# A change to a kernel

A Trainium2 kernel in raw Bass. Each change is traced through the code before it is run; then its result is given, and at the end why.

## The inputs

From the reference program:

~~~python
kernel_name = 'mk_seq_preln_d2_jaxref_r8_1d0784'
~~~

The reference program's inputs, by name, type and shape:

~~~text
L0_attn_x: float32 [2, 1024, 128]
L0_attn_Wq: float32 [128, 128]
L0_attn_Wk: float32 [128, 128]
L0_attn_Wv: float32 [128, 128]
L0_attn_Wo: float32 [128, 128]
L0_attn_W_gamma: float32 [16]
L0_attn_b_gamma: float32 [16]
L0_attn_W_lambda: float32 [16]
L0_attn_b_lambda: float32 [16]
L0_ffn_router_w: float32 [16, 128]
L0_ffn_bias: float32 [16]
L0_ffn_gate_w: float32 [16, 128, 128]
L0_ffn_up_w: float32 [16, 128, 128]
L0_ffn_down_w: float32 [16, 128, 128]
L0_ffn_sh_gate_w: float32 [128, 256]
L0_ffn_sh_up_w: float32 [128, 256]
L0_ffn_sh_down_w: float32 [256, 128]
L1_attn_A: float32 [128, 128]
L1_attn_B: float32 [128, 128]
L1_attn_C: float32 [128, 128]
L1_attn_gamma: float32 [128]
L1_attn_beta: float32 [128]
L1_ffn_q_w: float32 [128, 128]
L1_ffn_q_b: float32 [128]
L1_ffn_k_w: float32 [128, 64]
L1_ffn_k_b: float32 [64]
L1_ffn_v_w: float32 [128, 64]
L1_ffn_v_b: float32 [64]
L1_ffn_o_w: float32 [128, 128]
L1_ffn_o_b: float32 [128]
L1_ffn_router_w: float32 [128, 8]
L1_ffn_router_b: float32 [8]
L1_ffn_w1: float32 [8, 128, 256]
L1_ffn_b1: float32 [8, 256]
L1_ffn_w2: float32 [8, 256, 128]
L1_ffn_b2: float32 [8, 128]
~~~

## The kernel

This version passes the check below. Parts that the changes do not touch are left out, as marked.

~~~python
from contextlib import ExitStack
import concourse.bass as bass
from concourse import mybir
F32 = mybir.dt.float32
I32 = mybir.dt.int32
F16 = mybir.dt.float16
BF16 = mybir.dt.bfloat16
ALU = mybir.AluOpType
ACT = mybir.ActivationFunctionType
AX = mybir.AxisListType.X
B, T, D = 2, 1024, 128
P = 128
NT = B * T // P
TB = T // P
CH = 512
# ... lines 16 to 22 stand in the diff
HG = 4
NHG = H3 // HG
LN_EPS = 1e-5
ZSCALE = 64.0
RSQRT_SEED = float(0x5F3759DF)
class Chain:
    def __init__(self, eng, sem, base=0):
        self.eng, self.sem, self.base, self.n = eng, sem, base, 0
    def __call__(self, ins):
        self.n += 1
        ins.then_inc(self.sem, 1)
        self.eng.wait_ge(self.sem, self.base + self.n)
        return ins
# ... lines 36 to 40 left out
        link(nc.vector.scalar_tensor_tensor(out=t, in0=x, scalar=-0.5, in1=t, op0=ALU.mult, op1=ALU.mult))
        link(nc.vector.scalar_tensor_tensor(out=y, in0=t, scalar=1.5, in1=y, op0=ALU.add, op1=ALU.mult))
def ln_moments(nc, link, stats, small):
    mean, rstd, dif, cv = (small[:, k, :] for k in range(4))
    nc.vector.tensor_tensor(dif, stats[:, :, 1], stats[:, :, 4], ALU.subtract)
    nc.vector.tensor_tensor(mean, stats[:, :, 1], stats[:, :, 4], ALU.add)
    link(nc.vector.tensor_tensor(cv, stats[:, :, 2], stats[:, :, 5], ALU.add))
    nc.vector.tensor_scalar(mean, mean, 0.5, None, ALU.mult)
    nc.vector.tensor_scalar(cv, cv, 1.0 / D, LN_EPS, ALU.mult, ALU.add)
    link(nc.vector.tensor_tensor(dif, dif, dif, ALU.mult))
    link(nc.vector.scalar_tensor_tensor(out=cv, in0=dif, scalar=0.25, in1=cv, op0=ALU.mult, op1=ALU.add))
    rsqrt(nc, link, rstd, cv, dif)
def layer_norm(nc, link, dst, src, stats, small, done, n=NT):
    for i in range(n):
        ins = nc.vector.bn_stats(stats[:, i, :], src[:, i, :])
    link(ins)
    ln_moments(nc, link, stats, small)
# ... lines 58 to 63 stand in the diff
        def sb(name, shape, dt=F32):
            return ctx.enter_context(nc.sbuf_tensor(name, shape, dt))
        def sem(name):
            return ctx.enter_context(nc.semaphore(name))
        banks = ctx.enter_context(nc.psum_tensor("banks", [P, 8, 512], F32))
        ps = [banks[:, i, :] for i in range(8)]
        m = {
            "x": sb("x", [P, NT, D]), "xn": sb("xn", [P, NT, D]), "xT": sb("xT", [P, B * T]),
            "stats": sb("stats", [P, NT, 6]), "small": sb("small", [P, 4, NT]),
            "ident": sb("ident", [P, P]), "banks": banks,
        }
# ... lines 75 to 86 stand in the diff
        stored = sem("stored")
        with nc.Block() as block:
            @block.sync
            def _(sp):
                o = out.rearrange("b (i p) d -> p (b i) d", p=P)
                for c in range(NC):
                    sp.dma_start(o[:, 4 * c:4 * c + 4, :], m["x"][:, 4 * c:4 * c + 4, :]).then_inc(stored, 16)
                sp.wait_ge(stored, 16 * NC)
def scoped(nc, own):
    def sb(name, shape, dt=F32):
        return own.enter_context(nc.sbuf_tensor(name, shape, dt))
    def sem(name):
        return own.enter_context(nc.semaphore(name))
    return sb, sem
def gated_recurrence(nc, own, a, m, g, ps):
    sb, sem = scoped(nc, own)
    x, xn, xT, stats, small, ident = (m[k] for k in ("x", "xn", "xT", "stats", "small", "ident"))
# ... lines 104 to 106 left out
    par = sb("par", [P, 4, H1])
# ... lines 108 to 117 left out
    S = sb("S", [P, 2, T])
    qS = sb("qS", [P, 2, T])
    ld_w, ld_p, ld_o = sem("a_ld_w"), sem("a_ld_p"), sem("a_ld_o")
    dve, xn_done, xT_ps, xT_done = sem("a_dve"), sem("a_xn"), sem("a_xT_ps"), sem("a_xT")
    rep, proj, proj_out, kt_ps, ksq_done, s_done = (sem("a_" + n) for n in
                                                     ("rep", "proj", "proj_out", "kt", "ksq", "s"))
    z_done, th_done, gate_done, exp_ps, rho_out, u_done = (sem("a_" + n) for n in
                                                          ("z", "th", "gate", "exp", "rho", "u"))
    rho_spread, g_spread = sem("a_rho_spread"), sem("a_g_spread")
    k_ps, w_done, S_done, qS_done, o_ps = (sem("a_" + n) for n in ("kps", "w", "S", "qS", "o"))
    def spread(gate):
        return gate.rearrange("p i (h o) -> p (i h) o", o=1).broadcast_to([P, NT * H1, DK])
    with nc.Block() as block:
        @block.sync
        def _(sp):
            xin = a["x"].rearrange("b (i p) d -> p (b i) d", p=P)
            for c in range(NC):
                sp.dma_start(x[:, 4 * c:4 * c + 4, :], xin[:, 4 * c:4 * c + 4, :]).then_inc(g["ld_x"][c], 16)
# ... lines 136 to 182 left out
        def _(pe):
# ... lines 184 to 200 left out
            for c in range(NC):
# ... lines 202 to 207 left out
                for k in range(2):
                    for i in range(4):
                        mm = nc.tensor.transpose(ps[2 * (c % 2) + k][:, P * i:P * i + P],
# ... lines 211 to 217 left out
            def key_column(n):
                if n >= 2:
                    pe.wait_ge(w_done, n - 1)
                for h in range(2):
                    c = T * (n // DK) + CH * h
                    mm = nc.tensor.matmul(ps[2 * (n % 2) + h][:], wk_rep[:, n % DK, :], xT[:, c:c + CH],
# ... lines 224 to 226 left out
            for n in range(B * DK):
# ... lines 228 to 231 left out
                for i in range(TB):
                    mm = nc.tensor.matmul(ps[4 + 2 * b + i // 4][:, P * (i % 4):P * (i % 4) + P],
# ... lines 234 to 237 left out
        def _(ve):
# ... lines 239 to 258 left out
            for k in range(2):
                link(nc.vector.tensor_tensor(gat[:, k], s1[:], bc(2 * k), ALU.mult))
                ins = nc.vector.tensor_tensor(gat[:, k], gat[:, k], bc(2 * k + 1), ALU.add)
                if k == 0:
                    link(ins)
            ins.then_inc(z_done, 1)
            ve.wait_ge(th_done, 1)
# ... lines 266 to 272 left out
            for c in range(NC):
                ve.wait_ge(exp_ps, 2 * c + 2)
                cols = slice(CH * c, CH * c + CH)
                nc.vector.tensor_tensor(uT[:, cols], vT[:, cols], ps[2 * (c % 2) + 1][:], ALU.mult).then_inc(u_done, 1)
            ve.wait_ge(u_done, NC)
            ve.wait_ge(rho_out, NC)
            for n in range(B * DK):
                b = n // DK
                ve.wait_ge(k_ps, n + 1)
                for h in range(2):
                    ins = nc.vector.tensor_tensor(w[:, n % 2, CH * h:CH * h + CH],
                                                  uT[:, T * b + CH * h:T * b + CH * h + CH],
                                                  ps[2 * (n % 2) + h][:], ALU.mult)
                ins.then_inc(w_done, 1)
# ... lines 287 to 289 left out
                nc.vector.tensor_tensor_scan(S[:, n % 2, :], rhoE[:, T * b:T * b + T], w[:, n % 2, :], 0.0,
                                             ALU.mult, ALU.add).then_inc(S_done, 1)
            for b in range(B):
                ve.wait_ge(o_ps, DK * (b + 1))
                for h in range(2):
                    i = TB * b + 4 * h
                    xs = x[:, i:i + 4, :].rearrange("p i d -> p (i d)")
                    nc.vector.tensor_tensor(xs, xs, ps[4 + 2 * b + h][:], ALU.add)
def turn_tiles(nc, eng, ps, src, ident, ready, turned, first=0):
    for i in range(first, first + NT):
        eng.wait_ge(ready, i + 1)
        nc.tensor.transpose(ps[i // 4][:, P * (i % 4):P * (i % 4) + P], src[:, i, :], ident[:]).then_inc(turned, 1)
# ... lines 302 to 308 stand in the diff
    low_g = sb("b_low_g", [P, NG, NG])
    sc = sb("b_sc", [P, NT, E0])
    s = sb("b_s", [P, NT, E0])
    gs = sb("b_gs", [P, 6, NT, NG])
# ... lines 313 to 327 stand in the diff
            sp.dma_start(rw[:], a["router0"]).then_inc(ld_c, 16)
            sp.dma_start(bias[:], a["bias0"].rearrange("(o e) -> o e", o=1).broadcast_to([P, E0])).then_inc(ld_c, 16)
            sp.dma_start(low_e[:].rearrange("p i j -> p (i j)"),
# ... lines 331 to 344 stand in the diff
                act.wait_ge(xT_ps, 4 * c + 4)
                nc.scalar.copy(xT[:, CH * c:CH * c + CH], ps[c][:]).then_inc(xT_done, 1)
            act.wait_ge(logit, 1)
# ... lines 348 to 358 stand in the diff
            pe.wait_ge(ld_c, 64)
            pe.wait_ge(xT_done, NC)
            for i in range(NT):
# ... lines 362 to 393 stand in the diff
            nc.vector.memset(tot[:], 0.0).then_inc(hu_done, 2)
            nc.vector.memset(rk[:], 0.0).then_inc(acc_done, 2)
            layer_norm(nc, link, xn, x, stats, small, xn_done)
            ve.wait_ge(esig, 1)
            flat = lambda t: t.rearrange("p i e -> p (i e)")
            link(nc.vector.tensor_scalar(flat(sc[:]), flat(sc[:]), 1.0, None, ALU.add))
            link(nc.vector.reciprocal(flat(sc[:]), flat(sc[:])))
            link(nc.vector.tensor_tensor(s[:], sc[:], bias[:].rearrange("p (o e) -> p o e", o=1).broadcast_to([P, NT, E0]),
# ... lines 402 to 415 left out
            link(nc.vector.tensor_tensor(s_g, s_g, keep_e, ALU.mult))
            link(nc.vector.tensor_scalar(flat(keep), flat(keep), 1.0, None, ALU.subtract))
            link(nc.vector.tensor_tensor(s_g, s_g, keep_e, ALU.add))
            ranks(nc, link, rk[:], s[:], rank, low_e, E0)
            link(nc.vector.tensor_scalar(flat(rk[:]), flat(rk[:]), float(K0), None, ALU.is_lt))
            link(nc.vector.tensor_tensor(sc[:], sc[:], rk[:], ALU.mult))
            link(nc.vector.tensor_reduce(tot[:], sc[:], AX, ALU.add))
# ... lines 423 to 454 stand in the diff
    other = val.rearrange("p t (o j) -> p t o j", o=1).broadcast_to([P, NT, n, n])
    own = val.rearrange("p t (i o) -> p t i o", o=1).broadcast_to([P, NT, n, n])
    lower = low[:].rearrange("p (o i) j -> p o (i j)", o=1).broadcast_to([P, NT, n * n])
    nc.vector.tensor_tensor(gt, other, own, ALU.is_gt)
    link(nc.vector.tensor_tensor(eq, other, own, ALU.is_equal))
    link(nc.vector.tensor_tensor(scratch[:, 1, :, 0:n * n], scratch[:, 1, :, 0:n * n], lower, ALU.mult))
    link(nc.vector.tensor_tensor(gt, gt, eq, ALU.add))
    link(nc.vector.tensor_reduce(out, gt, AX, ALU.add))
# ... lines 463 to 470 stand in the diff
    gb = sb("c_gb", [P, 2, D])
    h1 = sb("c_h1", [P, RING, B], F16)
# ... lines 473 to 557 stand in the diff
            link(ins)
            ln_moments(nc, link, stats, small)
            for i in range(NT):
                ins = nc.vector.tensor_scalar(xn[:, i, :], ps[i // 4][:, P * (i % 4):P * (i % 4) + P],
                                              small[:, 0, i:i + 1], small[:, 1, i:i + 1], ALU.subtract, ALU.mult)
            link(ins)
            whole = lambda k: gb[:, k, :].rearrange("p (o e) -> p o e", o=1).broadcast_to([P, NT, D])
# ... lines 565 to 567 left out
def attention_experts(nc, own, a, m, g, ps):
    sb, sem = scoped(nc, own)
# ... lines 570 to 576 left out
GROUPS = B * NHG
UNITS = HG * TB
AHEAD = 4
PIECES = 4
PIECE = T // PIECES
TURN_AT = 6
MAX_AT = UNITS - 2
READ = 2 * PIECES
# ... lines 585 to 593 left out
def attention(nc, own, a, m, g, ps, mla):
    sb, sem = scoped(nc, own)
    x, xn, xT, stats, small, ident = (m[k] for k in ("x", "xn", "xT", "stats", "small", "ident"))
# ... lines 597 to 621 left out
    ld_c, dve, xn_done, xT_ps, xT_done = (sem("d_" + n) for n in ("ldc", "dve", "xn", "xT_ps", "xT"))
    qk_ps, qk_done, split, v_ps, v_done, hs_in = (sem("d_" + n) for n in ("qk_ps", "qk", "split", "v_ps", "v", "hs"))
    r_ps, r_out, km_done, qh_done, vs_done = (sem("d_" + n) for n in ("r_ps", "r_out", "km", "qh", "vs"))
    s_ps, s_max, m_done, qm_ps, qm_out = (sem("d_" + n) for n in ("s_ps", "smax", "m", "qm_ps", "qm_out"))
    e_ps, e_done, pv, ot_done, ot_ps, ao_done = (sem("d_" + n) for n in ("e_ps", "e", "pv", "ot", "ot_ps", "ao"))
# ... lines 627 to 640 left out
    with nc.Block() as block:
# ... lines 642 to 701 left out
        def _(pool):
# ... lines 703 to 705 left out
            nc.gpsimd.tensor_tensor(x[:], x[:], xn[:], ALU.add).then_inc(hs_in, 1)
            def one_head_rows(dst, side, n, done):
                for hh in range(HG):
                    src = rows[:, side, bass.ds(n, 1), :].rearrange("p o t -> p (o t)")
                    nc.gpsimd.tensor_tensor(dst[:, hh, :], src, col[:, 3 + hh:4 + hh].broadcast_to([P, T]), ALU.mult).then_inc(done, 1)
# ... lines 711 to 713 left out
            pool.wait_ge(ld_c, LOADS)
# ... lines 715 to 718 left out
            pool.wait_ge(v_done, B)
            pool.wait_ge(vs_done, 1)
            values_of(0, 0)
            def group(n, k, more):
                if more:
                    pool.wait_ge(s_ps, n * (2 * UNITS) + 2 * UNITS)
                    one_head_rows(qh[:, k], 0, n + 2, qh_done)
                pool.wait_ge(e_ps, n * UNITS + 1)
                one_head_rows(km[:, 1 - k], 1, n + 1, km_done)
                pool.wait_ge(pv, n * (TB * PIECES) + (READ + 1))
# ... lines 729 to 735 left out
        def _(pe):
            turn_tiles(nc, pe, ps, xn, ident, xn_done, xT_ps)
            pe.wait_ge(ld_c, LOADS)
            for c in range(NC):
                pe.wait_ge(xT_done, c + 1)
                nc.tensor.matmul(ps[4 + c][:], wqk[:], xT[:, CH * c:CH * c + CH], start=True, stop=True).then_inc(qk_ps, 1)
# ... lines 742 to 745 left out
            def spread(i):
                n, side, h = SPREADS[i]
                c = (n // NHG) * T + CH * h
                if i >= 6:
                    pe.wait_ge(r_out, i - 5)
                for k in range(PARTS):
                    if i < 4:
                        pe.wait_ge(split, PARTS * (c // CH) + k + 1)
# ... lines 754 to 774 stand in the diff
                for h in range(2):
                    nc.tensor.matmul(ps[h][:], idb[:], rows[:, 0, bass.ds(n, 1), CH * h:CH * h + CH].rearrange("p o t -> p (o t)"),
                                     start=True, stop=False, skip_group_check=True)
                    for i in range(4):
                        st = 4 * h + i
                        mm = nc.tensor.matmul(ps[h][:, P * i:P * i + P], mrow[:, st].rearrange("p h c -> p (h c)"), idb[:],
                                              start=False, stop=True, skip_group_check=True)
                    mm.then_inc(qm_ps, 1)
            def weights(n, k, u):
                tt, hh = u // HG, u % HG
                if not isinstance(n, int) or n or u >= 2:
                    pe.wait_ge(e_done, n * UNITS + (u - 1))
                for h in range(2):
                    mm = nc.tensor.matmul(ps[2 + 2 * (u % 2) + h][:], km[:, k, hh, P * tt:P * tt + P],
                                          qm[:, k, CH * h:CH * h + CH], start=True, stop=True)
                mm.then_inc(e_ps, 1)
            def values(n, k, v):
                tt, piece = v // PIECES, v % PIECES
                if piece == 0:
                    pe.wait_ge(e_done, n * UNITS + HG * (tt + 1))
                c = PIECE * piece
                for hh in range(HG):
                    mm = nc.tensor.matmul(ps[6 + c // CH][32 * hh:32 * hh + 32, c % CH:c % CH + PIECE], vs[:, k, tt, hh, :],
# ... lines 798 to 800 left out
                mm.then_inc(pv, 1)
            def turn_outputs(n, seen):
                pe.wait_ge(ot_done, n * 2 + 2)
                pe.wait_ge(s_max, seen)
                for i in range(TB):
                    mm = nc.tensor.transpose(ps[i // 4][:, P * (i % 4):P * (i % 4) + P], ot[:, P * i:P * i + P], ident[:])
                mm.then_inc(ot_ps, 1)
            def group(n, k, before, after):
                seen = lambda u: n * (2 * UNITS) + (2 * UNITS + 2 * (u + AHEAD))
                for u in range(UNITS):
# ... lines 811 to 817 stand in the diff
                        pe.wait_ge(vs_done, n + 2)
                    if u >= PIECES:
# ... lines 820 to 832 stand in the diff
                spread(i)
            pe.wait_ge(qh_done, HG)
            pe.wait_ge(v_done, B)
            done = 4
            for u in range(UNITS):
                scores(0, 0, u)
                while done < len(SPREADS) and done < 4 + (u + 1):
# ... lines 840 to 850 left out
            pe.wait_ge(ao_done, GROUPS - 1)
            turn_outputs(GROUPS - 1, GROUPS * 2 * UNITS)
            pe.wait_ge(ao_done, GROUPS)
            for i in range(NT):
                nc.tensor.transpose(ps[i // 4][0:LAT, P * (i % 4):P * (i % 4) + P], ao[:, i, :], ident[:]).then_inc(aoT_ps, 1)
            for c in range(NC):
                pe.wait_ge(aoT_done, c + 1)
                nc.tensor.matmul(ps[4 + c][:], wo[:], aoT[:, CH * c:CH * c + CH], start=True, stop=True).then_inc(mla_ps, 1)
        @block.vector
        def _(ve):
# ... lines 861 to 863 left out
            for c in range(NC):
# ... lines 865 to 871 left out
                if c == 0:
                    ve.wait_ge(ld_c, LOADS)
                    for b in range(B):
                        ve.wait_ge(v_ps, NT)
                        nc.vector.tensor_tensor(vall[:, NHG * b:NHG * b + NHG].rearrange("p g s h k -> p s g (h k)"),
                                                ps[b][:].rearrange("p (s g e) -> p s g e", s=TB, g=NHG),
                                                vb[:].rearrange("p (o g e) -> p o g e", o=1, g=NHG).broadcast_to([P, TB, NHG, HG * KPH]),
                                                ALU.add).then_inc(v_done, 1)
# ... lines 880 to 931 left out
    sb, sem = scoped(nc, own)
    x, ident = m["x"], m["ident"]
    wt = sb("e_wt", [P, 2, 4, D])
# ... lines 935 to 943 left out
    tot = sb("e_tot", [P, NT])
    combT = sb("e_combT", [E1, B * T])
    act_ = sb("e_act", [P, 2, 2, CH])
    ld_c, ld_w = sem("e_ld_c"), [sem("e_ld_w0"), sem("e_ld_w1")]
    b_cur = sem("e_b_cur")
    dve, logit, arg, ex_done, comb_done = (sem("e_" + n) for n in ("dve", "logit", "arg", "ex", "comb"))
    cT_ps, cT_done, b_ps, h_ps, act_done, y_ps, acc_done = (sem("e_" + n) for n in
                                                           ("cT_ps", "cT", "b_ps", "h", "act", "y", "acc"))
# ... lines 952 to 1006 left out
            def up(k, e, c):
                if k or c >= 2:
                    pe.wait_ge(act_done, e * (2 * NC) + 2 * (c - 1))
                for h in range(2):
                    nc.tensor.matmul(ps[2 * (c % 2) + h][:], wt[:, k, h, :], mla[:, CH * c:CH * c + CH],
                                     start=True, stop=True).then_inc(h_ps, 1)
            def down(k, e, c):
                pe.wait_ge(act_done, e * (2 * NC) + (2 * c + 2))
                pe.wait_ge(acc_done, e * NC + (c + 1))
                for i in range(4):
                    for h in range(2):
                        mm = nc.tensor.matmul(ps[4 + c % 2][:, P * i:P * i + P], act_[:, c % 2, h, P * i:P * i + P],
                                              wt[:, k, 2 + h, :], start=(h == 0), stop=(h == 1))
                mm.then_inc(y_ps, 1)
# ... lines 1021 to 1110 left out
~~~

## The check

Each version is built for the chip and then run in the instruction-level simulator with its race detector on. The run must end, and the outputs must be finite and agree with the reference within bounds. A version can fail by a data race, a semaphore race, a deadlock, NaN or inf, wrong values, a read of memory that it has not written, or a refusal by the build. The simulator fills memory that was never written with NaN and refuses most reads of bytes that still belong to an earlier tile.

## Change 1, to the kernel above

~~~diff
--- before.py
+++ after.py
@@ -16,7 +16,9 @@
 NC = B * T // CH
 H1, DK = 16, 8
 E0, NG, TKG, K0, NSH = 16, 4, 2, 4, 2
-W0 = E0 + NSH
+WR = 4
+SEG = 256
+SEGS = T // SEG
 H3, KPH = 16, 4
 LAT = H3 * KPH
 E1, TOPK = 8, 2
@@ -58,6 +60,9 @@
     for i in range(n):
         nc.vector.tensor_scalar(dst[:, i, :], src[:, i, :], small[:, 0, i:i + 1], small[:, 1, i:i + 1],
                                 ALU.subtract, ALU.mult).then_inc(done, 1)
+def seg_tiles(c):
+    n = SEG // P
+    return [b * TB + c * n + q for b in range(B) for q in range(n)]
 def build(nc, a, out, stage):
     ctx = ExitStack()
     with ctx:
@@ -75,12 +80,15 @@
         g = {"ld_x": [sem(f"ld_x{i}") for i in range(NC)], "ld_id": sem("ld_id")}
         with ExitStack() as own:
             gated_recurrence(nc, own, a, m, g, ps)
-        if stage >= 2:
-            with ExitStack() as own:
-                grouped_experts(nc, own, a, m, g, ps)
-        if stage >= 3:
-            with ExitStack() as own:
-                gelu_recurrence(nc, own, a, m, g, ps)
+        with ExitStack() as both:
+            m["wt"] = both.enter_context(nc.sbuf_tensor("wt", [P, WR, 3, D], F32))
+            m["comb"] = both.enter_context(nc.sbuf_tensor("comb", [P, NT, E0], F32))
+            if stage >= 2:
+                with ExitStack() as own:
+                    grouped_experts(nc, own, a, m, g, ps)
+            if stage >= 3:
+                with ExitStack() as own:
+                    gelu_recurrence(nc, own, a, m, g, ps)
         if stage >= 4:
             with ExitStack() as own:
                 attention_experts(nc, own, a, m, g, ps)
@@ -302,7 +310,8 @@
 def grouped_experts(nc, own, a, m, g, ps):
     sb, sem = scoped(nc, own)
     x, xn, xT, stats, small, ident = (m[k] for k in ("x", "xn", "xT", "stats", "small", "ident"))
-    wt = sb("b_wt", [P, 2, 3, D])
+    wt, comb = m["wt"], m["comb"]
+    wsh = sb("b_wsh", [P, NSH, 3, D])
     rw = sb("b_rw", [P, E0])
     bias = sb("b_bias", [P, E0])
     low_e = sb("b_low_e", [P, E0, E0])
@@ -313,15 +322,15 @@
     rank = sb("b_rank", [P, 2, NT, E0 * E0])
     rk = sb("b_rk", [P, NT, E0])
     tot = sb("b_tot", [P, NT])
-    comb = sb("b_comb", [P, NT, W0])
     th = sb("b_th", [P, 2, CH])
-    act_ = sb("b_act", [P, 4, CH])
-    ld_c, ld_w = sem("b_ld_c"), [sem("b_ld_w0"), sem("b_ld_w1")]
+    act_ = sb("b_act", [P, 2, CH])
+    ld_c, ld_s, ld_w = sem("b_ld_c"), sem("b_ld_s"), [sem(f"b_ld_w{j}") for j in range(WR)]
     dve, xn_done, xT_ps, xT_done = sem("b_dve"), sem("b_xn"), sem("b_xT_ps"), sem("b_xT")
     logit, esig = sem("b_logit"), sem("b_esig")
-    h_ps, u_ps, th_done, hu_done, h_free, y_ps, acc_done = (sem("b_" + n) for n in
-                                                          ("h", "u", "th", "hu", "hfree", "y", "acc"))
+    h_ps, u_ps, th_done, hu_done, y_ps, acc_done = (sem("b_" + n) for n in ("h", "u", "th", "hu", "y", "acc"))
     gtmp = sem("b_gtmp")
+    SHARED = NSH * NC
+    first = xT[:].rearrange("p (b t) -> p b t", b=B)[:, :, 0:SEG]
     with nc.Block() as block:
         @block.sync
         def _(sp):
@@ -331,14 +340,16 @@
                          a["low_e"].rearrange("(o e) -> o e", o=1).broadcast_to([P, E0 * E0])).then_inc(ld_c, 16)
             sp.dma_start(low_g[:].rearrange("p i j -> p (i j)"),
                          a["low_g"].rearrange("(o e) -> o e", o=1).broadcast_to([P, NG * NG])).then_inc(ld_c, 16)
-            w = a["moe0"].rearrange("(f k) r c -> k f r c", k=2)
-            for k in range(2):
-                sp.dma_start(wt[:, k].rearrange("p m c -> p (m c)"), w[k, 0]).then_inc(ld_w[k], 16)
-            with nc.sync.Fori(1, W0 // 2) as f:
-                for k in range(2):
-                    sp.wait_ge(y_ps, f * (2 * NC) + (k - 1) * NC)
-                    sp.dma_start(wt[:, k].rearrange("p m c -> p (m c)"),
-                                 w[k, bass.ds(f, 1)].rearrange("o r c -> r (o c)")).then_inc(ld_w[k], 16)
+            for k in range(NSH):
+                sp.dma_start(wsh[:, k].rearrange("p m c -> p (m c)"), a["moe0"][E0 + k]).then_inc(ld_s, 16)
+            w = a["moe0"][0:E0].rearrange("(f k) r c -> k f r c", k=WR)
+            for j in range(WR):
+                sp.dma_start(wt[:, j].rearrange("p m c -> p (m c)"), w[j, 0]).then_inc(ld_w[j], 16)
+            with nc.sync.Fori(1, E0 // WR) as f:
+                for j in range(WR):
+                    sp.wait_ge(y_ps, f * WR + (SHARED - WR + j + 1))
+                    sp.dma_start(wt[:, j].rearrange("p m c -> p (m c)"),
+                                 w[j, bass.ds(f, 1)].rearrange("o r c -> r (o c)")).then_inc(ld_w[j], 16)
         @block.scalar
         def _(act):
             for c in range(NC):
@@ -348,11 +359,13 @@
             nc.scalar.activation(sc[:].rearrange("p i e -> p (i e)"), ps[4][:, 0:NT * E0], ACT.Exp,
                                  scale=-1.0).then_inc(esig, 1)
             nc.scalar.preload_act_table(ACT.Tanh)
-            with nc.scalar.Fori(0, W0) as e:
-                for c in range(NC):
-                    act.wait_ge(h_ps, e * NC + (c + 1))
-                    act.wait_ge(hu_done, e * NC + (c + 1))
-                    nc.scalar.activation(th[:, c % 2, :], ps[c % 2][:], ACT.Tanh, scale=0.5).then_inc(th_done, 1)
+            def half_tanh(n, k):
+                act.wait_ge(h_ps, n + 1)
+                act.wait_ge(hu_done, n + 1)
+                nc.scalar.activation(th[:, k, :], ps[k][:], ACT.Tanh, scale=0.5).then_inc(th_done, 1)
+            with nc.scalar.Fori(0, (SHARED + E0) // 2) as f:
+                for k in range(2):
+                    half_tanh(f * 2 + k, k)
         @block.tensor
         def _(pe):
             turn_tiles(nc, pe, ps, xn, ident, xn_done, xT_ps)
@@ -362,32 +375,38 @@
                 mm = nc.tensor.matmul(ps[4][:, E0 * i:E0 * i + E0], xT[:, P * i:P * i + P], rw[:], start=True, stop=True)
             mm.then_inc(logit, 1)
             pe.wait_ge(esig, 1)
-            def up(k, e, c):
-                pe.wait_ge(hu_done, e * NC + (c + 1))
-                nc.tensor.matmul(ps[c % 2][:], wt[:, k, 0, :], xT[:, CH * c:CH * c + CH], start=True,
-                                 stop=True).then_inc(h_ps, 1)
-                nc.tensor.matmul(ps[2 + c % 2][:], wt[:, k, 1, :], xT[:, CH * c:CH * c + CH], start=True,
-                                 stop=True).then_inc(u_ps, 1)
-            def down(k, e, c):
-                pe.wait_ge(hu_done, e * NC + (c + 3))
-                pe.wait_ge(acc_done, e * NC + (c + 1))
+            def up(n, k, w, cols):
+                pe.wait_ge(hu_done, n + 1)
+                nc.tensor.matmul(ps[k][:], w[:, 0, :], cols, start=True, stop=True).then_inc(h_ps, 1)
+                nc.tensor.matmul(ps[2 + k][:], w[:, 1, :], cols, start=True, stop=True).then_inc(u_ps, 1)
+            def down(n, k, w):
+                pe.wait_ge(hu_done, n + 3)
+                pe.wait_ge(acc_done, n + 1)
                 for i in range(4):
-                    mm = nc.tensor.matmul(ps[4 + c % 2][:, P * i:P * i + P], act_[:, c, P * i:P * i + P],
-                                          wt[:, k, 2, :], start=True, stop=True)
+                    mm = nc.tensor.matmul(ps[4 + k][:, P * i:P * i + P], act_[:, k, P * i:P * i + P],
+                                          w[:, 2, :], start=True, stop=True)
                 mm.then_inc(y_ps, 1)
-                return mm
-            with nc.tensor.Fori(0, W0 // 2) as f:
-                for k in range(2):
-                    e = f * 2 + k
-                    pe.wait_ge(ld_w[k], f * 16 + 16)
-                    up(k, e, 0)
-                    up(k, e, 1)
-                    down(k, e, 0)
-                    up(k, e, 2)
-                    down(k, e, 1)
-                    up(k, e, 3)
-                    down(k, e, 2)
-                    down(k, e, 3)
+            pe.wait_ge(ld_s, 16 * NSH)
+            for n in range(SHARED):
+                c = n % NC
+                up(n, n % 2, wsh[:, n // NC], xT[:, CH * c:CH * c + CH])
+                if n:
+                    down(n - 1, 1 - n % 2, wsh[:, (n - 1) // NC])
+            pe.wait_ge(ld_w[0], 16)
+            up(SHARED, 0, wt[:, 0], first)
+            down(SHARED - 1, 1, wsh[:, NSH - 1])
+            with nc.tensor.Fori(0, E0 // WR - 1) as f:
+                for j in range(WR):
+                    nxt = (j + 1) % WR
+                    pe.wait_ge(ld_w[nxt], f * 16 + (16 if j + 1 < WR else 32))
+                    up(f * WR + (SHARED + j + 1), (j + 1) % 2, wt[:, nxt], first)
+                    down(f * WR + (SHARED + j), j % 2, wt[:, j])
+            for j in range(WR):
+                n = SHARED + E0 - WR + j
+                if j + 1 < WR:
+                    pe.wait_ge(ld_w[j + 1], 16 * (E0 // WR))
+                    up(n + 1, (j + 1) % 2, wt[:, j + 1], first)
+                down(n, j % 2, wt[:, j])
         @block.vector
         def _(ve):
             link = Chain(ve, dve)
@@ -423,32 +442,38 @@
             link(nc.vector.tensor_scalar(tot[:], tot[:], 1e-20, None, ALU.add))
             link(nc.vector.reciprocal(tot[:], tot[:]))
             link(nc.vector.tensor_scalar(tot[:], tot[:], 1.25, None, ALU.mult))
-            nc.vector.tensor_tensor(comb[:, :, 0:E0], sc[:],
-                                    tot[:].rearrange("p (i o) -> p i o", o=1).broadcast_to([P, NT, E0]), ALU.mult)
-            link(nc.vector.memset(comb[:, :, E0:W0], 0.5))
-            def silu(e, c):
-                ve.wait_ge(th_done, e * NC + (c + 1))
-                nc.vector.scalar_tensor_tensor(out=act_[:, c, :], in0=th[:, c % 2, :], scalar=1.0, in1=ps[c % 2][:],
+            link(nc.vector.tensor_tensor(comb[:], sc[:], tot[:].rearrange("p (i o) -> p i o", o=1).broadcast_to([P, NT, E0]),
+                                         ALU.mult))
+            def silu(n, k):
+                ve.wait_ge(th_done, n + 1)
+                nc.vector.scalar_tensor_tensor(out=act_[:, k, :], in0=th[:, k, :], scalar=1.0, in1=ps[k][:],
                                                op0=ALU.add, op1=ALU.mult).then_inc(gtmp, 1)
-                ve.wait_ge(u_ps, e * NC + (c + 1))
-                ve.wait_ge(gtmp, e * NC + (c + 1))
-                nc.vector.tensor_tensor(act_[:, c, :], act_[:, c, :], ps[2 + c % 2][:], ALU.mult).then_inc(hu_done, 1)
-            def accumulate(e, c):
-                ve.wait_ge(y_ps, e * NC + (c + 1))
-                for i in range(4 * c, 4 * c + 4):
-                    ins = nc.vector.scalar_tensor_tensor(out=x[:, i, :], in0=ps[4 + c % 2][:, P * (i % 4):P * (i % 4) + P],
-                                                         scalar=comb[:, i, bass.ds(e, 1)], in1=x[:, i, :],
-                                                         op0=ALU.mult, op1=ALU.add)
+                ve.wait_ge(u_ps, n + 1)
+                ve.wait_ge(gtmp, n + 1)
+                nc.vector.tensor_tensor(act_[:, k, :], act_[:, k, :], ps[2 + k][:], ALU.mult).then_inc(hu_done, 1)
+            def accumulate(n, k, tiles, weight):
+                ve.wait_ge(y_ps, n + 1)
+                for q, i in enumerate(tiles):
+                    ins = nc.vector.scalar_tensor_tensor(out=x[:, i, :], in0=ps[4 + k][:, P * q:P * q + P],
+                                                         scalar=weight(i), in1=x[:, i, :], op0=ALU.mult, op1=ALU.add)
                 ins.then_inc(acc_done, 1)
-            with nc.vector.Fori(0, W0) as e:
-                silu(e, 0)
-                silu(e, 1)
-                accumulate(e, 0)
-                silu(e, 2)
-                accumulate(e, 1)
-                silu(e, 3)
-                accumulate(e, 2)
-                accumulate(e, 3)
+            def shared(n):
+                accumulate(n, n % 2, range(4 * (n % NC), 4 * (n % NC) + 4), lambda i: 0.5)
+            def expert(n, k, e):
+                accumulate(n, k, seg_tiles(0), lambda i: comb[:, i, bass.ds(e, 1)])
+            silu(0, 0)
+            for n in range(1, SHARED):
+                silu(n, n % 2)
+                shared(n - 1)
+            silu(SHARED, 0)
+            shared(SHARED - 1)
+            with nc.vector.Fori(0, E0 // 2 - 1) as f:
+                for k in range(2):
+                    silu(f * 2 + (SHARED + 1 + k), 1 - k)
+                    expert(f * 2 + (SHARED + k), k, f * 2 + k)
+            silu(SHARED + E0 - 1, 1)
+            expert(SHARED + E0 - 2, 0, E0 - 2)
+            expert(SHARED + E0 - 1, 1, E0 - 1)
 def ranks(nc, link, out, val, scratch, low, n):
     gt = scratch[:, 0, :, 0:n * n].rearrange("p t (i j) -> p t i j", j=n)
     eq = scratch[:, 1, :, 0:n * n].rearrange("p t (i j) -> p t i j", j=n)
@@ -463,8 +488,12 @@
 def gelu_recurrence(nc, own, a, m, g, ps):
     sb, sem = scoped(nc, own)
     x, xn, xT, stats, small, ident = (m[k] for k in ("x", "xn", "xT", "stats", "small", "ident"))
+    wt, comb = m["wt"], m["comb"]
     HALF = 32
     RING = 2 * HALF
+    SLOT = RING // WR
+    ROUNDS = SEG // RING
+    GATE, TANH, UP, GATED, HIDDEN, DOWN, ADD = 0, 2, 4, 4, 8, 10, 12
     wABC = sb("c_w", [P, 3, D])
     A12 = sb("c_A12", [P, 2, D], F16)
     A1f = sb("c_A1f", [P, D])
@@ -473,85 +502,200 @@
     h2 = sb("c_h2", [P, RING, B], F16)
     hf = sb("c_hf", [P, RING, B])
     hall = sb("c_hall", [P, B, T])
-    ld_w, dve, xn_done, xT_ps, xT_done = (sem("c_" + n) for n in ("ldw", "dve", "xn", "xT_ps", "xT"))
+    xc = sb("c_xc", [P, 4, D])
+    cc = sb("c_cc", [P, 4, E0])
+    nx = sb("c_nx", [P, 4, D])
+    nxT = sb("c_nxT", [P, B, SEG])
+    stats4 = sb("c_stats4", [P, 4, 6])
+    small4 = sb("c_small4", [P, 4, 4])
+    th = sb("c_th", [P, 4, P])
+    hid = sb("c_hid", [P, 4, P])
+    ld_a, ld_w = sem("c_lda"), [sem(f"c_ld_w{j}") for j in range(WR)]
+    dve, nx_done, nxT_ps, nxT_done, xc_in = (sem("c_" + n) for n in ("dve", "nx", "nxT_ps", "nxT", "xc"))
     zero, split, h1_done, hf_done, h2_done, z_ps, kept = (sem("c_" + n) for n in
                                                          ("zero", "split", "h1", "hf", "h2", "z", "kept"))
-    y_ps, nrm, out_done = sem("c_y"), sem("c_nrm"), sem("c_out")
-    xs = xT[:].rearrange("p (b t) -> p t b", b=B)
+    gate_ps, up_ps, down_ps, th_done, gated, hid_done, added = (sem("c_" + n) for n in
+                                                               ("gate", "up", "down", "th", "gated", "hid", "added"))
+    y_ps, nrm = sem("c_y"), sem("c_nrm")
+    xv = x[:].rearrange("p (b c q) d -> p c b q d", b=B, q=SEG // P)
+    cv = comb[:].rearrange("p (b c q) e -> p c b q e", b=B, q=SEG // P)
+    pairs = lambda t: t[:].rearrange("p (b q) d -> p b q d", b=B)
+    def chunks(engine, body):
+        with engine.Fori(0, SEGS - 1) as c:
+            body(c, True)
+        body(SEGS - 1, False)
     with nc.Block() as block:
         @block.sync
         def _(sp):
             for k, name in enumerate(("AT", "BT", "CT")):
-                sp.dma_start(wABC[:, k, :], a[name]).then_inc(ld_w, 16)
+                sp.dma_start(wABC[:, k, :], a[name]).then_inc(ld_a, 16)
             for k, name in enumerate(("gamma", "beta")):
-                sp.dma_start(gb[:, k, :], a[name].rearrange("(o e) -> o e", o=1).broadcast_to([P, D])).then_inc(ld_w, 16)
+                sp.dma_start(gb[:, k, :], a[name].rearrange("(o e) -> o e", o=1).broadcast_to([P, D])).then_inc(ld_a, 16)
+            w = a["moe0"][0:E0].rearrange("(f k) r c -> k f r c", k=WR)
+            with nc.sync.Fori(0, SEGS - 1) as c:
+                with nc.sync.Fori(0, E0 // WR) as f:
+                    for j in range(WR):
+                        sp.wait_ge(down_ps, c * (4 * E0) + f * (4 * WR) + 4 * (j + 1))
+                        sp.dma_start(wt[:, j].rearrange("p m c -> p (m c)"),
+                                     w[j, bass.ds(f, 1)].rearrange("o r c -> r (o c)")).then_inc(ld_w[j], 16)
         @block.scalar
         def _(act):
-            for c in range(NC):
-                act.wait_ge(xT_ps, 4 * c + 4)
-                nc.scalar.copy(xT[:, CH * c:CH * c + CH], ps[c][:]).then_inc(xT_done, 1)
             nc.scalar.preload_act_table(ACT.Gelu)
-            with nc.scalar.Fori(0, T // RING) as r:
-                for s in range(RING):
-                    if s % HALF == 0:
-                        act.wait_ge(kept, r * 2 + (s // HALF + 1))
-                    z = ps[4 + 2 * (s // HALF) + s % 2][:, B * (s % HALF // 2):B * (s % HALF // 2) + B]
-                    act.wait_ge(z_ps, r * RING + (s + 1))
-                    nc.scalar.activation(h1[:, s, :], z, ACT.Gelu, scale=1.0 / ZSCALE).then_inc(h1_done, 1)
-                    nc.scalar.activation(hf[:, s, :], z, ACT.Gelu, scale=1.0 / ZSCALE).then_inc(hf_done, 1)
+            def chunk(c, beside):
+                act.wait_ge(nxT_ps, c + 1)
+                nc.scalar.copy(nxT[:].rearrange("p b t -> p (b t)"), ps[0][:]).then_inc(nxT_done, 1)
+                with nc.scalar.Fori(0, ROUNDS) as r:
+                    steps = c * SEG + r * RING
+                    tiles = c * (4 * E0) + r * (4 * WR)
+                    for s in range(RING):
+                        if s % HALF == 0:
+                            act.wait_ge(kept, c * (2 * ROUNDS) + r * 2 + (s // HALF + 1))
+                        z = ps[4 + 2 * (s // HALF) + s % 2][:, B * (s % HALF // 2):B * (s % HALF // 2) + B]
+                        act.wait_ge(z_ps, steps + (s + 1))
+                        nc.scalar.activation(h1[:, s, :], z, ACT.Gelu, scale=1.0 / ZSCALE).then_inc(h1_done, 1)
+                        nc.scalar.activation(hf[:, s, :], z, ACT.Gelu, scale=1.0 / ZSCALE).then_inc(hf_done, 1)
+                        i = s % SLOT - TANH
+                        if beside and 0 <= i < 4:
+                            act.wait_ge(gate_ps, tiles + (4 * (s // SLOT) + 2 * (i // 2) + 2))
+                            nc.scalar.activation(th[:, i, :], ps[i // 2][:, P * (i % 2):P * (i % 2) + P], ACT.Tanh,
+                                                 scale=0.5).then_inc(th_done, 1)
+            chunks(nc.scalar, chunk)
         @block.gpsimd
         def _(pool):
             nc.gpsimd.memset(hall[:, 0, 0:2], 0.0).then_inc(kept, 2)
-            with nc.gpsimd.Fori(0, T // RING) as r:
-                for k in range(2):
-                    pool.wait_ge(hf_done, r * RING + HALF * (k + 1))
-                    nc.gpsimd.tensor_copy(hall[:, :, bass.ds(r * RING + k * HALF, HALF)],
-                                          hf[:, HALF * k:HALF * k + HALF, :].rearrange("p t b -> p b t")).then_inc(kept, 1)
+            def chunk(c, beside):
+                if beside:
+                    pool.wait_ge(nx_done, c * 4 + 4)
+                    nc.gpsimd.tensor_copy(pairs(xc), xv[:, c + 1]).then_inc(xc_in, 1)
+                    nc.gpsimd.tensor_copy(pairs(cc), cv[:, c + 1]).then_inc(xc_in, 1)
+                with nc.gpsimd.Fori(0, ROUNDS) as r:
+                    for k in range(2):
+                        pool.wait_ge(hf_done, c * SEG + r * RING + HALF * (k + 1))
+                        nc.gpsimd.tensor_copy(hall[:, :, bass.ds(c * SEG + r * RING + k * HALF, HALF)],
+                                              hf[:, HALF * k:HALF * k + HALF, :].rearrange("p t b -> p b t")).then_inc(kept, 1)
+                if beside:
+                    pool.wait_ge(added, c * (4 * E0) + (4 * E0 + 4))
+                    nc.gpsimd.tensor_copy(xv[:, c + 1], pairs(xc)).then_inc(xc_in, 1)
+            for c in range(SEGS):
+                chunk(c, c < SEGS - 1)
         @block.tensor
         def _(pe):
-            turn_tiles(nc, pe, ps, xn, ident, xn_done, xT_ps)
-            pe.wait_ge(xT_done, NC)
             pe.wait_ge(zero, 2)
             pe.wait_ge(split, 1)
             def inputs(k, par, t0):
-                nc.tensor.matmul(ps[4 + 2 * k + par][:, 0:HALF], wABC[:, 1, :], xs[:, bass.ds(t0, HALF // 2, step=2), :],
+                nc.tensor.matmul(ps[4 + 2 * k + par][:, 0:HALF], wABC[:, 1, :],
+                                 nxT[:].rearrange("p b t -> p t b")[:, bass.ds(t0, HALF // 2, step=2), :],
                                  start=True, stop=True, skip_group_check=True)
-            with nc.tensor.Fori(0, T // RING) as r:
-                inputs(0, 0, r * RING)
-                inputs(0, 1, r * RING + 1)
-                for s in range(RING):
-                    prev = (s - 1) % RING
-                    z = ps[4 + 2 * (s // HALF) + s % 2][:, B * (s % HALF // 2):B * (s % HALF // 2) + B]
-                    pe.wait_ge(h1_done, r * RING + (s + 1))
-                    nc.tensor.matmul(z, A12[:, 1, :], h1[:, prev, :], start=False, stop=True, skip_group_check=True)
-                    nc.tensor.matmul(z, A12[:, 0, :], h1[:, prev, :], start=False, stop=True, skip_group_check=True)
-                    pe.wait_ge(h2_done, r * RING + (s + 1))
-                    nc.tensor.matmul(z, A12[:, 0, :], h2[:, prev, :], start=False, stop=True,
-                                     skip_group_check=True).then_inc(z_ps, 1)
-                    if s in (4, 5):
-                        inputs(1, s % 2, r * RING + (HALF + s % 2))
+            def beside_step(s, c, r, tiles):
+                j, w = s // SLOT, s % SLOT
+                before = tiles + 4 * j
+                if GATE <= w < GATE + 4 or UP <= w < UP + 4:
+                    up = w >= UP
+                    i = w % 4
+                    if w == GATE:
+                        pe.wait_ge(ld_w[j], c * (16 * (E0 // WR)) + r * 16 + 16)
+                        pe.wait_ge(added, before + 4)
+                    t = c * SEG + ((i // 2) * T + SEG + P * (i % 2))
+                    nc.tensor.matmul(ps[2 * up + i // 2][:, P * (i % 2):P * (i % 2) + P], wt[:, j, int(up), :],
+                                     xT[:, bass.ds(t, P)], start=True, stop=True).then_inc(up_ps if up else gate_ps, 1)
+                elif DOWN <= w < DOWN + 4:
+                    i = w - DOWN
+                    pe.wait_ge(hid_done, before + (2 * (i // 2) + 2))
+                    nc.tensor.matmul(ps[i // 2][:, P * (i % 2):P * (i % 2) + P], hid[:, i, :], wt[:, j, 2, :],
+                                     start=True, stop=True).then_inc(down_ps, 1)
+            def chunk(c, beside):
+                for i in range(4):
+                    pe.wait_ge(nx_done, c * 4 + (i + 1))
+                    mm = nc.tensor.transpose(ps[0][:, P * i:P * i + P], nx[:, i, :], ident[:])
+                mm.then_inc(nxT_ps, 1)
+                with nc.tensor.Fori(0, ROUNDS) as r:
+                    steps = c * SEG + r * RING
+                    tiles = c * (4 * E0) + r * (4 * WR)
+                    pe.wait_ge(nxT_done, c + 1)
+                    inputs(0, 0, r * RING)
+                    inputs(0, 1, r * RING + 1)
+                    for s in range(RING):
+                        prev = (s - 1) % RING
+                        z = ps[4 + 2 * (s // HALF) + s % 2][:, B * (s % HALF // 2):B * (s % HALF // 2) + B]
+                        pe.wait_ge(h1_done, steps + (s + 1))
+                        nc.tensor.matmul(z, A12[:, 1, :], h1[:, prev, :], start=False, stop=True, skip_group_check=True)
+                        nc.tensor.matmul(z, A12[:, 0, :], h1[:, prev, :], start=False, stop=True, skip_group_check=True)
+                        pe.wait_ge(h2_done, steps + (s + 1))
+                        nc.tensor.matmul(z, A12[:, 0, :], h2[:, prev, :], start=False, stop=True,
+                                         skip_group_check=True).then_inc(z_ps, 1)
+                        if beside:
+                            beside_step(s, c, r, tiles)
+                        if s in (SLOT - 2, SLOT - 1):
+                            inputs(1, s % 2, r * RING + (HALF + s % 2))
+            chunks(nc.tensor, chunk)
+            pe.wait_ge(kept, T // HALF + 2)
             for i in range(NT):
-                if i == 0:
-                    pe.wait_ge(kept, T // HALF + 2)
                 hp = hall[:].rearrange("p b t -> p (b t)")[:, P * i:P * i + P]
                 nc.tensor.matmul(ps[i // 4][:, P * (i % 4):P * (i % 4) + P], hp, wABC[:, 2, :],
                                  start=True, stop=True).then_inc(y_ps, 1)
         @block.vector
         def _(ve):
-            link = Chain(ve, dve)
+            NORM = 15
             nc.vector.memset(h1[:, RING - 1, :], 0.0).then_inc(h1_done, 1)
             nc.vector.memset(h2[:, RING - 1, :], 0.0).then_inc(h2_done, 1)
             nc.vector.memset(hf[:, RING - 1, :], 0.0).then_inc(zero, 2)
-            layer_norm(nc, link, xn, x, stats, small, xn_done)
-            ve.wait_ge(ld_w, 80)
+            nc.vector.memset(th[:], 0.0).then_inc(down_ps, 4)
+            nc.vector.memset(hid[:], 0.0).then_inc(added, 4)
+            def norm(n, link, tiles):
+                for i in range(4):
+                    ins = nc.vector.bn_stats(stats4[:, i, :], tiles[i])
+                link(ins)
+                ln_moments(nc, link, stats4, small4)
+                for i in range(4):
+                    nc.vector.tensor_scalar(nx[:, i, :], tiles[i], small4[:, 0, i:i + 1], small4[:, 1, i:i + 1],
+                                            ALU.subtract, ALU.mult).then_inc(nx_done, 1)
+                assert link.n == NORM
+            norm(0, Chain(ve, dve), [x[:, i, :] for i in seg_tiles(0)])
+            link = Chain(ve, dve, NORM)
+            ve.wait_ge(ld_a, 80)
             link(nc.vector.tensor_scalar(wABC[:, 0:2], wABC[:, 0:2], ZSCALE, None, ALU.mult))
             link(nc.vector.tensor_copy(A12[:, 0, :], wABC[:, 0, :]))
             link(nc.vector.tensor_copy(A1f[:], A12[:, 0, :]))
             nc.vector.tensor_tensor(A12[:, 1, :], wABC[:, 0, :], A1f[:], ALU.subtract).then_inc(split, 1)
-            with nc.vector.Fori(0, T // RING) as r:
-                for s in range(RING):
-                    ve.wait_ge(hf_done, r * RING + (s + 1))
-                    nc.vector.tensor_tensor(h2[:, s, :], hf[:, s, :], h1[:, s, :], ALU.subtract).then_inc(h2_done, 1)
+            LINKS = NORM + link.n
+            def beside_step(s, c, r, tiles):
+                j, w = s // SLOT, s % SLOT
+                before = tiles + 4 * j
+                if GATED <= w < GATED + 4:
+                    i = w - GATED
+                    ve.wait_ge(th_done, before + (2 * (i // 2) + 2))
+                    nc.vector.scalar_tensor_tensor(out=hid[:, i, :], in0=th[:, i, :], scalar=1.0,
+                                                   in1=ps[i // 2][:, P * (i % 2):P * (i % 2) + P],
+                                                   op0=ALU.add, op1=ALU.mult).then_inc(gated, 1)
+                elif HIDDEN <= w < HIDDEN + 4:
+                    i = w - HIDDEN
+                    ve.wait_ge(up_ps, before + (2 * (i // 2) + 2))
+                    ve.wait_ge(gated, before + (i + 1))
+                    nc.vector.tensor_tensor(hid[:, i, :], hid[:, i, :], ps[2 + i // 2][:, P * (i % 2):P * (i % 2) + P],
+                                            ALU.mult).then_inc(hid_done, 1)
+                elif ADD <= w < ADD + 4:
+                    i = w - ADD
+                    if s == ADD:
+                        ve.wait_ge(xc_in, c * 3 + 2)
+                    ve.wait_ge(down_ps, before + (2 * (i // 2) + 6))
+                    nc.vector.scalar_tensor_tensor(out=xc[:, i, :], in0=ps[i // 2][:, P * (i % 2):P * (i % 2) + P],
+                                                   scalar=cc[:, i, bass.ds(r * WR + j, 1)], in1=xc[:, i, :],
+                                                   op0=ALU.mult, op1=ALU.add).then_inc(added, 1)
+            def chunk(c, beside):
+                with nc.vector.Fori(0, ROUNDS) as r:
+                    steps = c * SEG + r * RING
+                    tiles = c * (4 * E0) + r * (4 * WR)
+                    for s in range(RING):
+                        ve.wait_ge(hf_done, steps + (s + 1))
+                        nc.vector.tensor_tensor(h2[:, s, :], hf[:, s, :], h1[:, s, :], ALU.subtract).then_inc(h2_done, 1)
+                        if beside:
+                            beside_step(s, c, r, tiles)
+                if beside:
+                    ve.wait_ge(added, c * (4 * E0) + (4 * E0 + 4))
+                    norm(c + 1, Chain(ve, dve, c * NORM + LINKS), [xc[:, i, :] for i in range(4)])
+            chunks(nc.vector, chunk)
+            link = Chain(ve, dve, LINKS + (SEGS - 1) * NORM)
+            ve.wait_ge(xc_in, 3 * (SEGS - 1))
             for i in range(NT):
                 ve.wait_ge(y_ps, i + 1 if i % 4 else i + 4)
                 ins = nc.vector.bn_stats(stats[:, i, :], ps[i // 4][:, P * (i % 4):P * (i % 4) + P])
@@ -754,21 +898,21 @@
                     mm = nc.tensor.matmul(bank_of(i)[:], sel[:, n % NHG, side, k, :], part[:, k, c:c + CH],
                                           start=(k == 0), stop=(k == PARTS - 1))
                 mm.then_inc(r_ps, 1)
-            def scores(n, k, u):
-                for h in range(2):
+            def scores(n, k, u, halves=(0, 1)):
+                for h in halves:
                     if not isinstance(n, int) or n or u:
                         pe.wait_ge(s_max, n * (2 * UNITS) + (2 * u + h - 1))
                     nc.tensor.matmul(ps[h][:], qh[:, k, u % HG, P * (u // HG):P * (u // HG) + P],
                                      rows[:, 1, bass.ds(n, 1), CH * h:CH * h + CH].rearrange("p o t -> p (o t)"),
                                      start=True, stop=True).then_inc(s_ps, 1)
-            def scores_after(n, k, u, after):
+            def scores_after(n, k, u, after, h):
                 if u + AHEAD < UNITS:
                     if after >= 1:
-                        scores(n + 1, 1 - k, u + AHEAD)
+                        scores(n + 1, 1 - k, u + AHEAD, (h,))
                 elif after >= 2:
-                    if u + AHEAD == UNITS:
+                    if u + AHEAD == UNITS and h == 0:
                         pe.wait_ge(qh_done, n * HG + 3 * HG)
-                    scores(n + 2, k, u + AHEAD - UNITS)
+                    scores(n + 2, k, u + AHEAD - UNITS, (h,))
             def q_and_max(n, seen):
                 pe.wait_ge(m_done, n + 1)
                 pe.wait_ge(s_max, seen)
@@ -811,7 +955,20 @@
                     if u == 0:
                         pe.wait_ge(qm_out, n * 2 + 2)
                         pe.wait_ge(km_done, n * HG + HG)
+                    if before and u == TURN_AT:
+                        turn_outputs(n - 1, seen(u) if after else GROUPS * 2 * UNITS)
+                    if not (before and u == TURN_AT) and not (after and u == MAX_AT + 1):
+                        scores_after(n, k, u, after, 0)
                     weights(n, k, u)
+                    if before and u == TURN_AT:
+                        pe.wait_ge(ao_done, n)
+                        scores_after(n, k, u, after, 0)
+                    if after and u == MAX_AT + 1:
+                        pe.wait_ge(qm_out, n * 2 + 4)
+                        scores_after(n, k, u, after, 0)
+                        scores_after(n, k, u, after, 1)
+                    else:
+                        scores_after(n, k, u, after, 1)
                     if before and u < PIECES:
                         values(n - 1, 1 - k, UNITS - PIECES + u)
                     if u == PIECES:
@@ -820,13 +977,6 @@
                         if before and u in (PIECES, PIECES + 2):
                             pe.wait_ge(ot_done, n * 2 - 1 + (u - PIECES) // 2)
                         values(n, k, u - PIECES)
-                    if before and u == TURN_AT:
-                        turn_outputs(n - 1, seen(u) if after else GROUPS * 2 * UNITS)
-                    if before and u == TURN_AT and after:
-                        pe.wait_ge(ao_done, n)
-                    if u == MAX_AT + 1 and after:
-                        pe.wait_ge(qm_out, n * 2 + 4)
-                    scores_after(n, k, u, after)
                     if u == MAX_AT and after:
                         q_and_max(n + 1, seen(u + 1) if after == 2 else GROUPS * 2 * UNITS)
             for i in range(4):
~~~

### Trace

1. Hunks in order.
- Constants: WR=4, SEG=256, SEGS=4; W0 goes.
- `seg_tiles`: for c=0 it gives tiles [0,1,8,9].
- `build`: `wt` [P,4,3,D] and `comb` [P,16,16] live across two blocks.
- `grouped_experts`: `wsh`, `act_` with 2 slots, `ld_s`, four `ld_w`. Eight shared units come first, then 16 expert units, each on segment 0 only. PSUM banks 0-5.
- `gelu_recurrence`: chunks of 256 steps, with the experts of segment c+1 beside the steps. Banks 0-3 serve experts, 4-7 serve z. New semaphores include gate, up, down, th, gated, hid, added, nx, nxT, xc.
- `attention`: scores split by half and moved ahead of `weights`; the turn of outputs is moved too.

2. Weight slots in the grouped block. The load waits `y_ps >= f*WR + (SHARED - WR + j + 1)`. At f=1, j=0 that is 9, the ninth `down` (n=8, expert 0, slot 0). At f=3, j=3 it is 20, n=19, expert 11, slot 3. The PE waits `ld_w[nxt]`: at f=0, j=3 slot 0 at 32; at f=2, j=3 slot 0 at 64. The final part waits 64 for slots 1-3. Each slot receives 1+3 loads = 64. The counts agree.

3. PSUM and `act_` with two slots. `hu_done` starts at 2 and `up(n)` waits n+1, so silu n-2 is done before banks k and 2+k are rewritten. `down(n)` waits `hu_done` n+3 (silu n) and `acc_done` n+1. With a start of 2, that covers accumulates 0..n-2, which frees bank 4+k. Is `act_[k]` rewritten by silu(n) while `down(n-2)` reads it? The DVE runs accumulate(n-2), which waits `y_ps >= n-1`, before silu(n). Closed. ACT makes 12*2 = 24 calls, matching 8+16 units.

4. Parities and the DVE loop. Fori f=0..6: `silu(2f+9+k, 1-k)`, then `expert(2f+8+k, k, 2f+k)`. First trip: silu 9, expert 8, silu 10, expert 9. Last trip ends with silu 22, expert 21. Tail: silu(23,1), expert(22,0,14), expert(23,1,15). All 16 experts are covered.

5. The x tiles. Before the change, neighbouring accumulates had different c, hence different tiles. Now every `expert` uses `seg_tiles(0)`: `out=x[:, i, :] ... in1=x[:, i, :]` for i in 0,1,8,9. Is the write of unit n ordered before the read of unit n+1? In the loop, silu(n+2) stands between: it issues the `gtmp` instruction after accumulate(n), then waits `gtmp >= n+3`. The wait on a later instruction of the same queue covers accumulate(n), just as `ln_moments` lets the link on `cv` cover the unlinked `dif` and `mean`. Shared(7) to expert(8) has silu(9) between. Loop trips are closed.

6. The tail has no silu between expert(22) and expert(23). After the first, the only wait is `ve.wait_ge(y_ps, 24)`. Its producer, `down(23)`, waits `hu_done >= 26`, which is silu 23, issued before expert(22). It also waits `acc_done >= 24`, which is 2+22 increments, accumulates 0..21. Neither includes accumulate(22), whose increment takes `acc_done` to 25. Nothing waits 25 before expert(23) reads x[:,0,:], x[:,1,:], x[:,8,:], x[:,9,:].

7. Does queue order alone suffice? The Trainium skill, on the Vector engine, says the DRAIN does not make a same-engine read-after-write safe; it measures a semaphore or one intervening DVE op as removing the stale read. Here each tile has three instructions between, so silicon may well give right numbers. A race detector looks for an ordering edge, however, not a distance. The kernel supplies an edge elsewhere even at a distance: `ve.wait_ge(u_done, NC)` after four disjoint multiplies, and the new `ve.wait_ge(added, c * (4 * E0) + (4 * E0 + 4))` before `bn_stats` of `xc[:,0]`, which was written four instructions earlier. The tail lacks this edge. It stands as an unordered read-after-write on x.

8. Gelu block, expert windows of 16 steps. `down_ps` and `added` start at 4 through memsets. SP waits 4, 8, 12, 16 at f=0: expert e loads after expert e-1's downs. That is late but live, since e-1's downs are at w=10..13 and e's gate at w=16. PE waits `ld_w[j] >= c*64 + r*16 + 16`; four loads a chunk per slot agree. Can down increments mix with the memset's 4? The first down needs `ld_w[0]`, which needs `down_ps >= 4`. Ordered.

9. Banks 0-3. Tanh on bank 0 waits gate 2. Gated reads of bank 0 wait `th_done` 2. Downs into bank 0 wait `hid_done` 2, after those reads. Adds of bank 0 wait `down_ps` 6 = 4+2, while PE writes bank 1. The next gate waits `added` at before+4, for expert 1 that is 8 = 4+4 adds. No bank is shared. At each wait the producer step is earlier (w=4 needs ACT w=3; w=12 on PE needs DVE w=11), so there is no cycle.

10. Chunk hand-over. Pool writes `xc` after `nx_done` c*4+4, the end of norm c's reads. `xc_in` takes 3 per chunk; DVE waits c*3+2, and 9 at the end before using x. The transpose into `ps[0]` follows the norm, which follows all adds; `nxT_done` gates the next use of bank 0. Chain base: 15+3 = 18 = LINKS, then c*15. The 15 rests partly on the omitted `rsqrt` lines.
Tile mapping: t = c*256 + (i//2)*1024 + 256 + 128*(i%2) equals `128 * seg_tiles(c+1)[i]`, and `xv[:, c+1]` agrees. z inputs for the second half at s=14,15 go to banks 6 and 7, before s=32 needs them and after the previous round's reads.

11. Attention. UNITS=32. `seen(6)` equals the scores through unit 9, all issued by u=5. At u=31 both halves wait `qm_out`. `q_and_max` at u=30 waits `seen(31)`, the scores issued through u=30. The printed counts hold; the DVE order there is left out.

12. Weighing. Counts, banks and weight slots close. One gap remains, from step 6: the last two `expert` calls read and write the same four x tiles with no semaphore between. It lies on every schedule and is met in the second block, before the new recurrence runs. The doubt is whether same-queue distance satisfies the detector; the kernel's own waits suggest it does not. The forecast is a data race on x.

Verdict before the run: it fails with a data race (chance of passing: 30 in 100).

### Result

The version failed with a data race.

~~~text
RaceCondition: Single-core race (core 0)
READ(x) without proper synchronization with prior op WRITE(x) which is DVE instruction #357, but this READ is only synchronized with DVE instructions through #356.
Prior Instruction I-1348 : DVE TensorScalarPtr wait:S[b_y]>=23 out=[dt.float32@x_set:[[2048, 128], [1, 128]]] in=[dt.float32@banks_set+2048:[[4096, 128], [1, 128]], dt.float32@comb_set+14:[[256, 128], [1, 1]], dt.float32@x_set:[[2048, 128], [1, 128]]] op0=AluOpType.mult reverse0=False op1=AluOpType.add reverse1=False apply_transpose=False is_tensor_scalar_addr=False is_scalar_tensor_tensor=True is_tensor_tensor_scan=False negate_second_output=False 
Current Instruction I-1353 : DVE TensorScalarPtr wait:S[b_y]>=24 out=[dt.float32@x_set:[[2048, 128], [1, 128]]] in=[dt.float32@banks_set+2560:[[4096, 128], [1, 128]], dt.float32@comb_set+15:[[256, 128], [1, 1]], dt.float32@x_set:[[2048, 128], [1, 128]]] op0=AluOpType.mult reverse0=False op1=AluOpType.add reverse1=False apply_transpose=False is_tensor_scalar_addr=False is_scalar_tensor_tensor=True is_tensor_tensor_scan=False negate_second_output=False 
~~~

## Trying a fix

Step 6 of the trace found this fault. I-1348, waiting `b_y` >= 23, is `expert(SHARED + E0 - 2, 0, E0 - 2)`, whose `x` write is DVE #357; I-1353, waiting 24, is expert 15 reading it. The orderings reach only #356. The repair supplies `acc_done` at 2+23 = 25.

~~~diff
--- before.py
+++ after.py
@@ -474,4 +474,5 @@
             silu(SHARED + E0 - 1, 1)
             expert(SHARED + E0 - 2, 0, E0 - 2)
+            ve.wait_ge(acc_done, SHARED + E0 + 1)
             expert(SHARED + E0 - 1, 1, E0 - 1)
 def ranks(nc, link, out, val, scratch, low, n):
~~~

Accumulate 22 brings `acc_done` to 2+23 = 25, exactly `SHARED + E0 + 1`, and it precedes the wait in the same queue, so all four tiles are ordered and no deadlock arises. The other accumulates on shared tiles have a `gtmp` wait between them. No memory is added. The remaining risk is a second fault in the new recurrence or the moved attention scores, which this run may not have reached; their printed counts close. Chance of passing: 77 in 100.

The patched version failed with a data race.

~~~text
RaceCondition: Single-core race (core 0)
WRITE(c_xc) without proper synchronization with prior op READ(c_xc) which is Pool instruction #41, but this WRITE is only synchronized with Pool instructions through #38.
Prior Instruction I-2217 :  PL TensorCopy wait:S[c_added]>=68 out=[dt.float32@x_set+256:[[2048, 128], [1024, 2], [1, 256]]] in=[dt.float32@c_xc_set:[[512, 128], [1, 512]]]  update:S[c_xc]++1
Current Instruction I-2219 :  PL TensorCopy wait:S[c_nx]>=8 out=[dt.float32@c_xc_set:[[512, 128], [1, 512]]] in=[dt.float32@x_set+512:[[2048, 128], [1024, 2], [1, 256]]]  update:S[c_xc]++1
~~~

### A second try, on top of the first

The first fault is gone; this one, in the next block, was hidden behind it. I-2217 is Pool's copy of `xc` to `xv[:, 1]` in chunk 0, waiting `added` >= 68. I-2219, waiting `nx_done` >= 8, is chunk 1's copy from `xv[:, 2]` into `xc`. The change wrote both. #41 is the read, #33 to #40 the eight `kept` copies. The norm behind `nx_done` 8 follows ACT, whose last wait in chunk 0 is `kept` >= 8: 2 from the memset and six copies, #33 to #38. Nothing orders the read. Step 10 weighed only the norm's reads. The repair tried here waits for the outgoing copy's own increment: `xc_in` reaches 3 per chunk, so 3c+3. Placed behind that copy, it guards each refill. The refill of `cc` needs nothing: its readers are DVE adds before the norm.

~~~diff
--- before.py
+++ after.py
@@ -578,4 +578,5 @@
                     pool.wait_ge(added, c * (4 * E0) + (4 * E0 + 4))
                     nc.gpsimd.tensor_copy(xv[:, c + 1], pairs(xc)).then_inc(xc_in, 1)
+                    pool.wait_ge(xc_in, c * 3 + 3)
             for c in range(SEGS):
                 chunk(c, c < SEGS - 1)
~~~

Each chunk adds two increments at its start and one after the outgoing copy, so 3c+3 is reached by Pool's own earlier work and the wait cannot block. The next two increments come behind the wait, so the count cannot be filled early. The read of `xc` is then ordered before its refill. Other reuses of `nx`, `th`, `hid` and banks 0 to 3 are ordered by printed waits. The unrun attention block and left-out lines remain the risk. Chance of passing: 80 in 100.

The patched version passed the check.

The run confirms both waits together: the detector accepts the tail at `acc_done` 25 and each refill of `xc` behind 3c+3; the patched version was not run on a chip. They cure both faults with real edges and keep the whole change. In exchange, before the last chunk Pool waits out its copy ahead of the `kept` copies. A wait just before the refill, for chunks after the first, would also do.

## Why change 1 failed

The messages give the deciding rule: for the detector, queue order alone on the vector engine or on Pool does not order two accesses to the same bytes when one of them is a write; it takes a wait on a counted increment of the earlier access, or of a later compute instruction on its queue, or an explicit drain. Before the change, neighbouring accumulates took different column blocks of x, so the tail needed no such edge.

The second fault falls under the same rule for a write after a read. `xc` is one buffer, which Pool both copies out and refills. A consumer's semaphore, here the norm's `nx_done`, covers Pool's outgoing read only if its chain includes an increment at or after that read. The chain ends at an earlier `kept` copy.

On a chip, three vector instructions stand between the write and read of a tile. The Trainium skill, on the Vector engine, measured one intervening operation as removing the stale read, so likely only the checker objects (not run).

The trace in hindsight. Step 6 decided the first fault. The result settles step 7's doubt: distance on the queue does not satisfy the detector.

Step 7 is false on "written four instructions earlier": between the add to `xc[:,0]` and `bn_stats` stand three adds and three `h2` subtractions, so it is seven earlier.

Step 1 is false in part on the attention scores: only the first half moves ahead of `weights`, and not where a turn of outputs or the wait for `qm_out` stands in that unit; the second half still follows `weights`. This had no part in either fault.

Step 12's "One gap remains" is false, as the second run showed. Step 10 ordered Pool's refill of `xc` only after the norm's reads and left out the read in Pool's own copy to `xv[:, c + 1]`.

Step 10's 15 and step 11's vector order rested on omitted lines; the patched version passed with them unchanged.

To carry over. When a change makes successive in-place accumulations hit the same tiles, check the peeled tail of the pipelined loop as well as its body: find which semaphore value covers the immediately preceding accumulate, because the detector does not accept the vector engine's queue order alone. Do the same for a staging buffer that one engine both drains and refills.
